# A change to a kernel

A Trainium2 kernel in raw Bass for eight cores. Each change is traced through the code before it is run; then its result is given, and at the end why.

## The inputs

From the reference program:

~~~python
kernel_name = 'mk_adj_preln_d1_adj_r2_325dd4'
~~~

The reference program's inputs, by name, type and shape, before any split over the cores:

~~~text
x: float32 [128, 120, 512]
adj: float32 [120, 120]
L0_gnn_W1: float32 [512, 128]
L0_gnn_b1: float32 [128]
L0_gnn_W2: float32 [128, 512]
L0_gnn_b2: float32 [512]
L0_gnn_g_w: float32 [128, 120]
L0_gnn_g_b: float32 [128]
L0_gnn_th_w: float32 [128, 120]
L0_gnn_th_b: float32 [128]
L0_gnn_ph_w: float32 [128, 120]
L0_gnn_ph_b: float32 [128]
L0_gnn_wo_w: float32 [120, 128]
L0_gnn_wo_b: float32 [120]
L0_gnn_bn_gamma: float32 [120]
L0_gnn_bn_beta: float32 [120]
L0_gnn_bn_mean: float32 [120]
L0_gnn_bn_var: float32 [120]
~~~

## The kernel

This version passes the check below. Parts that the changes do not touch are left out, as marked.

~~~python
from contextlib import ExitStack
import numpy as np
import concourse.bass as bass
from concourse import mybir
from concourse.alu_op_type import AluOpType as ALU
F32, F32R = mybir.dt.float32, mybir.dt.float32r
ACT = mybir.ActivationFunctionType
AX = mybir.AxisListType.X
P = 128
N, D, HID, CORES = 120, 512, 128, 8
BATCH = 128 // CORES
N1 = N + 1
# ... lines 13 to 16 left out
LEAF = 15
LEAF_AT = LEAF + 1
SCHEDULE = (("Lk X2", "S", "rS", "A1", "Ln dp", "", "", "c", "cL c2", "Lmax e2", "t3 rE", "dlt"),
            ("", "", "", "", "den", "", "", "rden", "ns", "o", "nf f o2", "thr X1 rc2"))
LATE = ("Lk", "X2")
SWEEPS = 48
# ... lines 23 to 25 left out
RUN = 15
RUNS = N // RUN
EPS = 2.0 ** -24
LN_EPS = 1e-5
BN_EPS = 1e-5
def shape_constants():
    p = np.arange(P)[:, None]
    n = np.arange(N)[None, :]
    parts = {
# ... lines 35 to 37 left out
        "last": np.broadcast_to(p == N - 1, (P, P)),
        "index": np.broadcast_to(n, (P, N)),
        "row": p,
        "frac": np.broadcast_to(np.arange(1, TRIED_MOST + 1)[None, :], (P, TRIED_MOST)),
# ... lines 42 to 50 left out
class Chain:
    def __init__(self, engine, sem):
        self.engine, self.sem, self.n = engine, sem, 0
    def mark(self, ins):
        self.n += 1
        ins.then_inc(self.sem, 1)
    def wait(self, back=0):
        if self.n > back:
            self.engine.wait_ge(self.sem, self.n - back)
    def link(self, ins):
        self.mark(ins)
        self.wait()
# ... lines 63 to 66 left out
def gnn_block(nc, x, adj, W1, b1, W2, b2, g_w, g_b, th_w, th_b, ph_w, ph_b, wo_w, wo_b,
              bn_gamma, bn_beta, bn_mean, bn_var, consts, out):
    _, at = shape_constants()
    with ExitStack() as ctx:
        def sb(name, *shape):
            return ctx.enter_context(nc.sbuf_tensor(name, list(shape), F32))
# ... lines 73 to 76 left out
        bank = [ctx.enter_context(nc.psum_tensor(f"bank{i}", [P, 512], F32)) for i in range(8)]
# ... lines 78 to 106 left out
        RXS = sb("RXS", P, 2, N)
        RPS = sb("RPS", P, 2, N)
        yv = sb("yv", P, STEPS)
        sq = sb("sq", P, STEPS)
        SG = sb("SG", P, STEPS)
        SB = sb("SB", P, STEPS)
        v1 = sb("v1", P, STEPS)
        rv = sb("rv", P, STEPS)
        nw = sb("nw", P, STEPS)
        xms = sb("xms", P, STEPS)
        colp = sb("colp", P, STEPS)
        cols = sb("cols", P, STEPS)
        xsb = sb("xsb", P, STEPS)
        gam = sb("gam", P, STEPS)
        gr = sb("gr", P, STEPS)
        q1 = sb("q1", P, STEPS)
        q2 = sb("q2", P, STEPS)
        k2 = sb("k2", P, STEPS)
        qg = sb("qg", P, STEPS)
        TR = sb("TR", 1, 2 * N + 1)
        T = sb("T", P, 2 * N + 1)
        QT = sb("QT", P, N)
        V = sb("V", P, STEPS)
        VL = sb("VL", P, STEPS)
        dg = sb("dg", P, 4)
        PW = sb("PW", P, 2, STEPS)
        PT = sb("PT", P, 2, STEPS)
        VT = sb("VT", P, N)
        WT = sb("WT", P, N)
        junk = sb("junk", 1, N)
        LT = sb("LT", P, 2 * LEAF + 1)
        lv = sb("lv", P, 4)
        lf = sb("lf", 1, 512)
        LR = sb("LR", 1, 2 * LEAF + 1)
        REC = sb("REC", 1, SWEEPS + 2, 32)
        RS = sb("RS", P, 32)
        RW = sb("RW", 1, 6, SWEEPS + 1)
        nF = sb("nF", 1, SWEEPS)
        PO = sb("PO", P, 2, SWEEPS)
        PB = sb("PB", P, 3, SWEEPS + 1)
        PK = sb("PK", P, 6, SWEEPS + 1)
        PC = sb("PC", P, 8)
        bi = sb("bi", P, 32)
        nE2 = sb("nE2", P, N)
        sg = sb("sg", P, TRIED_MOST)
        Qs = sb("Qs", P, N * TRIED_MOST)
        Qu = sb("Qu", P, LEAF * TRIED_LAST)
        Qc = sb("Qc", P, LEAF * TRIED_LAST)
        DD = sb("DD", P, 2, N)
        NE = sb("NE", P, 2, N)
        ZZ = sb("ZZ", P, RUN + 2, 2 * RUNS, 2)
        zt = sb("zt", P, 2 * RUNS, 2)
        zs_ = sb("zs_", P, 2, 2 * RUNS, 2)
        edge = sb("edge", P, 2, TRIED)
        RR = sb("RR", P, 2, RUNS)
        ry = sb("ry", P, 2, 2, 2)
        rr = sb("rr", P, 2)
        PP = sb("PP", P, RUN + 1, 2 * RUNS)
        rP = sb("rP", P, RUN + 1, 2 * RUNS)
        XB = sb("XB", P, 8, N + 2)
        rq = sb("rq", P, 2, TRIED_MOST)
        cnt = sb("cnt", P, TRIED_MOST)
# ... lines 169 to 174 stand in the diff
        st = sb("st", P, 2, 8)
        scr = sb("scr", P, D)
        rl = sb("rl", P, 2, D)
        rlT = sb("rlT", P, 2, DC, N)
        Y = sb("Y", P, BATCH * HID)
        yb = sb("yb", P, 2, HID)
        xres = sb("xres", P, 2, D)
        hT = sb("hT", P, 2, N)
        hTH = sbr("hTH", P, 2, N)
        hTL = sbr("hTL", P, 2, N)
        outA = sb("outA", P, D)
        outH = sbr("outH", P, 2, D)
        outL = sbr("outL", P, 2, D)
        psiH = sbr("psiH", P, 2, HALF)
        psiL = sbr("psiL", P, 2, HALF)
        w2H = sbr("w2H", P, D)
        w2L = sbr("w2L", P, D)
        fw = sb("fw", P, 3, HID)
        fwH = sbr("fwH", P, 3, HID)
        fwL = sbr("fwL", P, 3, HID)
        phP = sb("phP", P, 2, HALF)
        gP = sb("gP", P, 2, HALF)
        nmax = sb("nmax", P, 2, DC)
        ssum = sb("ssum", P, 2, DC)
        rsum = sb("rsum", P, 2, DC)
        pr = sb("pr", P, DC, HALF)
        prn = sb("prn", P, DC, HALF)
        prH = sbr("prH", P, 2, D)
        prL = sbr("prL", P, 2, D)
        gTH = sbr("gTH", P, 2, 2, N)
        gTL = sbr("gTL", P, 2, 2, N)
        res = sb("res", P, 2, D)
        s_adj = sem("adjacency_and_constants_loaded")
        s_w = sem("weights_loaded")
        s_v = sem("vector_step")
        s_setup = sem("setup_on_act")
        s_setp = sem("setup_on_pe")
        s_setv = sem("setup_on_dve")
        s_ls = sem("leaf_sign_ready")
        s_bn = sem("batch_norm_ready")
        s_w1 = sem("first_weights_scaled")
        s_x = sem("x_ready")
        s_dx = sem("x_dots")
        s_sq = sem("norm_ready")
        s_ax = sem("x_products")
        s_y = sem("y_ready")
        s_dy = sem("y_dots")
        s_rr = sem("pivot_dot")
        s_rv = sem("reciprocals_ready")
        s_sb = sem("norm_reciprocal_ready")
        s_gr = sem("factors_ready")
        s_xsb = sem("x_over_norm_ready")
        s_xms = sem("x_factor_ready")
        s_colp = sem("column_half_updated")
        s_col = sem("column_updated")
        s_pg = sem("p_ready")
        s_qg = sem("q_ready")
        s_row = sem("update_rows")
        s_xrow = sem("update_x_rows")
        s_rx = sem("x_rows_copied")
        s_Aq = sem("matrix_half_updated")
# ... lines 236 to 354 left out
        def _(dve):
            ch = Chain(dve, s_v)
            TS, TT, STT = dve.tensor_scalar, dve.tensor_tensor, dve.scalar_tensor_tensor
            def dot(acc, a, b):
                return dve.tensor_tensor_reduce(junk[0:1, 0:a.shape[-1]], a, b, 1.0, 0.0, ALU.mult, ALU.add, acc)
            def absolute(to, a):
                return STT(out=to, in0=a, scalar=-1.0, in1=a, op0=ALU.mult, op1=ALU.max)
# ... lines 362 to 375 left out
            ch.mark(dve.tensor_reduce(col[0:N, 0:1], A, AX, ALU.add))
            ch.link(TT(L1[0:N, :], A, ident[0:N, 0:N], ALU.mult))
            ch.link(dve.tensor_reduce(col[0:N, 1:2], L1[0:N, :], AX, ALU.add))
# ... lines 379 to 400 left out
            lo, w, wk, t0, t1 = (bi[:, i:i + 1] for i in range(5))
            lam, half = bi[:, 5:6], bi[:, 6:7]
            def shifted(q, n, tried):
                return q[:, 0:n * tried].rearrange("p (i k) -> p i k", k=tried)
            def by_shift(v, n, tried):
                return v.unsqueeze(2).broadcast_to([P, n, tried])
            def by_row(v, n, tried):
                return v.unsqueeze(1).broadcast_to([P, n, tried])
            def bisect(call, n, a, e, an):
                h = (n + 1) // 2
                rad, tmp = ev[:, 0, 0:n], ev[:, 1, 0:n]
                ch.mark(absolute(rad, e))
                ch.mark(absolute(tmp, an))
# ... lines 414 to 419 left out
                ch.mark(dve.tensor_reduce(t0, tmp, AX, ALU.max))
                ch.mark(TT(rad, a, rad, ALU.subtract))
                ch.wait()
                ch.link(dve.tensor_reduce(lo, rad, AX, ALU.min))
                ch.link(TS(lo, lo, -1e-5, None, ALU.add))
                ch.link(TT(w, t0, lo, ALU.subtract))
                ch.link(TS(w, w, 1.0 + 1e-6, 1e-5, ALU.mult, ALU.add))
                def counts(tried):
                    Q, r0, r1 = shifted(Qs, n, tried), rq[:, 0, 0:tried], rq[:, 1, 0:tried]
                    ch.link(TT(Q, by_shift(a, n, tried), by_row(sg[:, 0:tried], n, tried), ALU.subtract))
                    for i in range(1, h):
# ... lines 431 to 435 left out
                        ch.mark(dve.reciprocal(r0, Q[:, i - 1, :]))
                        if pair:
                            if i > 1:
                                ch.wait(back=1)
                            ch.mark(dve.reciprocal(r1, Q[:, j + 1, :]))
# ... lines 441 to 448 left out
                    ch.link(dve.reciprocal(r1, Q[:, h, :]))
# ... lines 450 to 452 left out
                    ch.link(dve.tensor_reduce(cnt[:, 0:tried], Q.rearrange("p i k -> p k i"), AX, ALU.add))
# ... lines 454 to 458 left out
                ch.link(TT(below, by_row(cnt[:, 0:TRIED_FIRST], N, TRIED_FIRST), by_shift(index, N, TRIED_FIRST), ALU.is_le))
                dve.tensor_reduce(CC[:, :], below, AX, ALU.add).then_inc(s_ind, 1)
                dve.wait_ge(s_cs, call)
                ch.link(TT(t1[0:N], bank[2][0:N, 0:1], wk[0:N], ALU.mult))
                ch.mark(TT(lo[0:N], lo[0:N], t1[0:N], ALU.add))
# ... lines 464 to 470 left out
                ch.mark(TS(sg[:, 0:TRIED], cnt[:, 0:TRIED], 0.0, None, ALU.is_le))
# ... lines 472 to 474 left out
                ch.mark(dve.tensor_reduce(t1, sg[:, 0:TRIED], AX, ALU.add))
                ch.wait(back=1)
                ch.mark(dve.tensor_reduce(bi[:, 14:16], edge[:, :, :], AX, ALU.max))
                ch.wait(back=1)
                ch.link(TT(t1, t1, wk, ALU.mult))
                ch.mark(TT(lo, lo, t1, ALU.add))
                ch.link(dve.tensor_copy(w, wk))
            def round_whole(n, a):
# ... lines 483 to 485 left out
                al, up, dn = (ev[:, i, 0:n] for i in range(3))
# ... lines 487 to 492 left out
                for i in range(1, n):
                    j = n - 1 - i
                    ch.wait(back=1)
                    ch.mark(dve.reciprocal(r0, Q[:, i - 1, :]))
                    ch.wait(back=1)
                    ch.mark(dve.reciprocal(r1, B[:, j + 1, :]))
# ... lines 499 to 506 left out
                ch.link(dve.tensor_reduce(count, K_.rearrange("p i k -> p k i"), AX, ALU.add))
                ch.link(TS(count, count, row_no, None, ALU.is_le))
                ch.link(dve.tensor_reduce(t1, count, AX, ALU.add))
                ch.link(TS(t1, t1, 1.0, None, ALU.max))
                ch.link(TS(count, number, t1, None, ALU.is_equal))
                ch.mark(dve.tensor_tensor_reduce(r0, count, shifts, 1.0, 0.0, ALU.mult, ALU.add, lam))
# ... lines 513 to 516 left out
                ch.mark(dve.tensor_reduce(dn, Q, AX, ALU.add))
                ch.wait(back=1)
                ch.mark(dve.tensor_reduce(up, B, AX, ALU.add))
                ch.mark(TS(al, a, lam, None, ALU.subtract))
                ch.wait(back=1)
                ch.mark(dve.reciprocal(ev[:, 4, 0:n - 1], dn[:, 0:n - 1]))
                ch.mark(dve.reciprocal(ev[:, 3, 1:n], up[:, 1:n]))
# ... lines 524 to 534 left out
            def factors(a, beside_products):
                ch.mark(TS(DD[:, 0, :], a, lam, None, ALU.subtract))
                ch.mark(TS(DD[:, 1, :], a[:, ::-1], lam, None, ALU.subtract))
                def at_(t, i):
                    return t.rearrange("p g (b i) -> p (g b) i", i=RUN)[:, :, i].unsqueeze(2).broadcast_to([P, 2 * RUNS, 2])
# ... lines 540 to 553 left out
                ends = ZZ[:, RUN:RUN + 2, :, :].rearrange("p i (g b) v -> p i g b v", g=2)
                ch.mark(dve.reciprocal(rr[:, :], ends[:, 0, :, 0, 0]))
                beside()
                ch.wait()
                ch.mark(STT(out=RR[:, :, 1], in0=rr[:, :], scalar=1e30, in1=ends[:, 1, :, 0, 0], op0=ALU.min, op1=ALU.mult))
                beside()
                ch.wait()
                for b in range(1, RUNS - 1):
                    ch.mark(TT(ry[:, 0, :, :], ends[:, :, :, b, 0], RR[:, :, b].unsqueeze(1).broadcast_to([P, 2, 2]), ALU.mult))
                    beside()
                    ch.wait()
                    ch.mark(TT(ry[:, 1, :, :], ry[:, 0, :, :], ends[:, :, :, b, 1], ALU.add))
                    beside()
                    ch.wait()
                    ch.mark(dve.reciprocal(rr[:, :], ry[:, 1, 0, :]))
# ... lines 569 to 573 left out
                by_run = RR[:, :, :].rearrange("p g b -> p (g b)").unsqueeze(1).broadcast_to([P, RUN + 1, 2 * RUNS])
                ch.link(TT(PP[:, :, :], ZZ[:, 1:RUN + 2, :, 0], by_run, ALU.mult))
                ch.link(STT(out=PP[:, :, :], in0=PP[:, :, :], scalar=0.0, in1=ZZ[:, 1:RUN + 2, :, 1], op0=ALU.add, op1=ALU.add))
                ch.link(dve.reciprocal(rP[:, :, :], PP[:, :, :]))
# ... lines 578 to 581 left out
                up, dn, ru, rd = (ev[:, i, 0:N] for i in range(1, 5))
# ... lines 583 to 585 left out
            def twisted(n, e, an, refine, al, ends_too):
                _, up, dn, ru, rd, z = (ev[:, i, 0:n] for i in range(6))
                ch.wait()
                gam, oh2 = ev[:, 6, 0:n], ev[:, 7, 0:n]
                cum = ev[:, 6, 1:n + 1]
                gs, yt, yb, Pd, Pu = (XB[:, i, 0:n] for i in range(5))
                FD, FU = XB[:, 5, 1:n + 1], XB[:, 6, 0:n]
                if ends_too:
                    ch.mark(dve.reciprocal(rd[:, n - 1:n], dn[:, n - 1:n]))
                    ch.mark(dve.reciprocal(ru[:, 0:1], up[:, 0:1]))
                ch.link(TT(gam, dn, up, ALU.add))
                ch.link(TT(gs, gam, al, ALU.subtract))
                ch.link(absolute(gam, gs))
                ch.link(dve.tensor_reduce(t0, gam, AX, ALU.min))
                ch.link(TS(oh2, gam, t0, None, ALU.is_le))
                ch.link(dve.tensor_tensor_scan(ev[:, 6, 1:n + 1], oh2, oh2, 0.0, ALU.max, ALU.max))
                ch.mark(dve.memset(ev[:, 6, 0:1], 0.0))
                ch.wait()
                ch.link(TT(oh2, oh2, ev[:, 6, 0:n], ALU.is_gt))
                ch.mark(dve.tensor_tensor_reduce(yt, oh2, gs, 1.0, 0.0, ALU.mult, ALU.add, t1))
# ... lines 606 to 608 left out
                ch.mark(STT(out=Pu, in0=Pu, scalar=t1, in1=ru, op0=ALU.mult, op1=ALU.mult))
                ch.wait(back=1)
                ch.mark(TS(Pd, Pd, t1, -1.0, ALU.mult, ALU.mult))
                ch.mark(STT(out=FU, in0=ru, scalar=-1.0, in1=e, op0=ALU.mult, op1=ALU.mult))
                ch.mark(STT(out=FD, in0=rd, scalar=-1.0, in1=an, op0=ALU.mult, op1=ALU.mult))
# ... lines 614 to 645 left out
                al = ev[:, 0, 0:n]
                ch.mark(TT(al, z, z, ALU.mult))
                ch.mark(dve.tensor_tensor_reduce(gs, z, zs[1], 1.0, 0.0, ALU.mult, ALU.add, bi[:, 11:12]))
                ch.wait(back=1)
                ch.link(dve.tensor_reduce(t0, al, AX, ALU.add))
                ch.mark(TT(t1, t1, bi[:, 11:12], ALU.mult))
                ch.mark(dve.reciprocal(bi[:, 12:13], t0))
                ch.wait()
                ch.link(STT(out=lam, in0=bi[:, 12:13], scalar=t1, in1=lam, op0=ALU.mult, op1=ALU.add))
            (S, Lmax, base, A1_, rS, dp, e2, t3, rE, d_l, dlt, sd, d_m, dd, root, den, rden, ns, lmin, e2s) = (
                lf[:, 400 + i:401 + i] for i in range(20))
            Ln, c_, cL, c2, o2, rc2, X1, X2, Lk, q1_, q2_, q3_ = (
# ... lines 658 to 661 left out
            def wide(v):
                return v.broadcast_to([1, LEAF])
# ... lines 664 to 668 left out
            def did(name, ins):
                lc.mark(ins)
# ... lines 671 to 673 left out
            def leaf_step(name, s):
                nf, f, thr = nF[:, s:s + 1], RW[:, 0, s:s + 1], RW[:, 1, s:s + 1]
# ... lines 676 to 679 left out
                elif name == "rS":
                    after("S")
                    did("rS", dve.reciprocal(rS, S))
# ... lines 683 to 685 left out
                elif name == "Lmax":
                    after("S")
                    did("Lmax", dve.tensor_reduce(Lmax, L, AX, ALU.max))
# ... lines 689 to 694 left out
                elif name == "c":
                    dve.wait_ge(s_dp, s + 1)
                    did("c", TT(c_, o_was, wide(dp), ALU.subtract))
                elif name == "cL":
                    after("c", "Ln")
                    did("cL", TT(cL, c_, Ln, ALU.mult))
                elif name == "c2":
                    after("c")
                    did("c2", TT(c2, c_, c_, ALU.mult))
                elif name == "e2":
                    after("cL")
                    did("e2", dot2(q1_, e2, cL, c_, init=1e-30))
# ... lines 707 to 710 left out
                elif name == "rE":
                    after("e2")
                    did("rE", dve.reciprocal(rE, e2))
# ... lines 714 to 719 left out
                elif name == "rden":
                    after("den")
                    did("rden", dve.reciprocal(rden, den))
# ... lines 723 to 731 left out
                elif name == "rc2":
                    after("o2")
                    did("rc2", dve.reciprocal(rc2, o2))
# ... lines 735 to 737 left out
                elif name == "f":
                    dve.wait_ge(s_ld, s + 1)
                    did("f", TT(f, dd, e2s, ALU.is_ge))
                elif name == "thr":
                    after("nf", "Lmax")
                    did("thr", TS(thr, nf, 1e30, Lmax, ALU.mult, ALU.add))
# ... lines 744 to 746 left out
                elif name == "Lk":
                    after("thr")
                    did("Lk", STT(out=Lk, in0=L, scalar=thr, in1=Ln, op0=ALU.is_lt, op1=ALU.mult))
# ... lines 750 to 758 left out
            def leaf_begin():
# ... lines 760 to 770 left out
                ch.link(TS(t0, LT[:, 2 * LEAF:2 * LEAF + 1], -1.0, None, ALU.mult))
                ch.link(TT(t0, t0, LT[:, 2 * LEAF:2 * LEAF + 1], ALU.min))
                ch.link(TT(La[:, LEAF - 1:LEAF], La[:, LEAF - 1:LEAF], t0, ALU.add))
# ... lines 774 to 776 left out
                twisted(LEAF, Le, Ln_, LEAF_REFINE, ev[:, 0, 0:LEAF], True)
                ch.mark(dve.tensor_copy(lv[:, 0:1], lam))
                ch.link(dve.reciprocal(t1, t0))
                ch.mark(TS(lv[:, 1:2], ev[:, 0, 0:1], t1, None, ALU.mult))
                TS(lv[:, 2:3], ev[:, 0, LEAF - 1:LEAF], t1, None, ALU.mult).then_inc(s_setv, 1)
# ... lines 782 to 784 left out
                ch.link(dve.tensor_reduce(lmin, LAM, AX, ALU.min))
# ... lines 786 to 790 left out
                did("S", dve.tensor_reduce(S, L0, AX, ALU.add))
            lc = Chain(dve, s_leaf)
            for k in range(STEPS):
# ... lines 794 to 819 left out
                dve.reciprocal(SB[0:m, c], SG[0:m, c]).then_inc(s_sb, 1)
                leaf_part(k, 2)
                ch.wait()
                dve.reciprocal(rv[0:m, c], v1[0:m, c]).then_inc(s_rv, 1)
# ... lines 824 to 826 left out
                ch.mark(TT(um[0:m], yv[0:m, c], SB[0:m, c], ALU.mult))
                dve.wait_ge(s_rv, k + 1)
                leaf_part(k, 4)
                if k > 0:
                    dve.wait_ge(s_col, k)
                ch.wait()
                ch.mark(TT(dm[0:n], cols[0:n, c] if k > 0 else A1[0:n, n:n + 1], um[0:n], ALU.subtract))
                leaf_part(k, 5)
                dve.wait_ge(s_dy, k + 1)
                ch.mark(STT(out=nw[0:m, c], in0=SB[0:m, c], scalar=xy[0:m, c], in1=y1[0:m, c],
                            op0=ALU.mult, op1=ALU.subtract))
                ch.wait(back=1)
                TT(F[0:n, 3 * k + 4:3 * k + 5], dm[0:n], rv[0:n, c], ALU.mult).then_inc(s_pg, 1)
                leaf_part(k, 6)
                ch.wait()
                dve.wait_ge(s_xms, k + 1)
                STT(out=x_(k + 1, n), in0=xms[0:n, c], scalar=nw[0:n, c], in1=um[0:n],
                    op0=ALU.mult, op1=ALU.add).then_inc(s_x, 1)
                leaf_part(k, 7)
                dve.wait_ge(s_rr, k + 1)
                ch.mark(STT(out=q1[0:m, c], in0=SG[0:m, c], scalar=r11[0:m, c], in1=y1[0:m, c],
                            op0=ALU.mult, op1=ALU.subtract))
                leaf_part(k, 8)
                ch.wait()
                ch.mark(TT(q2[0:m, c], q1[0:m, c], nw[0:m, c], ALU.add))
                leaf_part(k, 9)
                ch.wait()
                dve.wait_ge(s_gr, 2 * k + 2)
                ch.mark(STT(out=k2[0:m, c], in0=q2[0:m, c], scalar=-1.0, in1=gr[0:m, c], op0=ALU.mult, op1=ALU.mult))
                leaf_part(k, 10)
                ch.wait()
                dve.wait_ge(s_pg, k + 1)
                STT(out=qg[0:n, c], in0=x_(k, n), scalar=k2[0:n, c], in1=F[0:n, 3 * k + 4:3 * k + 5],
                    op0=ALU.mult, op1=ALU.add).then_inc(s_qg, 1)
                leaf_part(k, 11)
            lc.wait()
            dve.memset(RW[:, 2:6, :], 0.0).then_inc(s_rd, 1)
            a, e = T[:, 0:N], T[:, N:2 * N]
            ch.mark(dve.tensor_copy(TR[0:1, N + 1:N + 1 + STEPS], SG[0:1, :]))
            ch.mark(TT(TR[0:1, 1:1 + STEPS], SB[0:1, :], SB[0:1, :], ALU.mult))
            ch.mark(dve.tensor_copy(TR[0:1, 2 * N - 1:2 * N], x_(STEPS, 1)))
            dve.wait_ge(s_A, STEPS)
            ch.mark(dve.tensor_copy(TR[0:1, N - 1:N], A1[0:1, 0:1]))
            dve.wait_ge(s_end, 1)
            ch.mark(dve.tensor_copy(TR[0:1, 0:1], bank[3][0:1, 16:17]))
            ch.wait(back=3)
            ch.link(TT(TR[0:1, 1:1 + STEPS], TR[0:1, 1:1 + STEPS], xy[0:1, :], ALU.mult))
            TS(TR[0:1, 0:N], TR[0:1, 0:N], 1.0, None, ALU.add).then_inc(s_T, 1)
            X = F[:, 3:3 + 3 * STEPS].rearrange("p (k g) -> p k g", g=3)[0:N, :, 0]
            ch.mark(TT(V[0:N, :], X, SB[0:N, :], ALU.mult))
            ch.wait()
            TT(V[0:N, :], ident[0:N, 1:N - 1][:, ::-1], V[0:N, :], ALU.subtract).then_inc(s_V, 1)
            dve.wait_ge(s_T, 2)
            ch.link(dve.tensor_copy(T[:, :], bank[3][:, 0:2 * N + 1]))
            VV = bank[2][0:STEPS, 0:STEPS]
            dve.wait_ge(s_G, 1)
            ch.link(TT(VL[0:STEPS, :], VV, ident[0:STEPS, 0:STEPS], ALU.mult))
            ch.link(dve.tensor_reduce(dg[0:STEPS, 0:1], VL[0:STEPS, :], AX, ALU.add))
            ch.link(dve.reciprocal(dg[0:STEPS, 1:2], dg[0:STEPS, 0:1]))
            ch.link(TS(dg[0:STEPS, 2:3], dg[0:STEPS, 1:2], -2.0, None, ALU.mult))
            STT(out=PW[0:STEPS, 0, :], in0=VV, scalar=dg[0:STEPS, 2:3], in1=above[0:STEPS, 0:STEPS],
# ... lines 888 to 894 stand in the diff
                yield
                lc.wait()
                lc.mark(TT(rows_[:, 4], rows_[:, 4], fr, ALU.subtract))
                yield
                lc.wait()
                lc.mark(TS(act_, rows_[:, 4], LEAF - 2.5, None, ALU.is_lt))
                yield
                lc.wait()
                lc.mark(TT(aa, act_, fr, ALU.mult))
                yield
                lc.wait()
                TT(aa, act_, aa, ALU.subtract).then_inc(s_lp, 1)
                yield
                yield
                yield
                dve.wait_ge(s_lq, 1)
                lc.mark(dve.tensor_copy(PO[0:LEAF, :, :], bank[5][0:LEAF, 0:128].rearrange("p (g s) -> p g s", g=2)[:, :, 0:SWEEPS]))
                yield
                lc.mark(dve.tensor_copy(PB[0:LEAF, :, 0:SWEEPS],
                                        bank[6][0:LEAF, 0:3 * (SWEEPS + 1)].rearrange("p (g s) -> p g s", g=3)[:, :, 0:SWEEPS]))
                yield
                oT, LT_ = PO[0:LEAF, 0, :], PO[0:LEAF, 1, :]
                thrB, aaB, actB = (PB[0:LEAF, i, 0:SWEEPS] for i in range(3))
                keep, fac, neg, oW = (PK[0:LEAF, i, 0:SWEEPS] for i in range(4))
                latest, Wx = PK[0:LEAF, 4, :], PK[0:LEAF, 5, :]
                lc.wait()
                lc.mark(TT(keep, LT_, thrB, ALU.is_lt))
                yield
                lc.mark(TT(fac, oT, oT, ALU.mult))
                yield
                lc.mark(dve.tensor_tensor_scan(latest[:, 0:SWEEPS][:, ::-1], aaB[:, ::-1], aaB[:, ::-1], 0.0, ALU.max, ALU.max))
                yield
                lc.wait(back=1)
                lc.mark(STT(out=keep, in0=actB, scalar=0.5, in1=keep, op0=ALU.is_lt, op1=ALU.max))
                yield
                lc.mark(STT(out=fac, in0=fac, scalar=-1.0, in1=aaB, op0=ALU.add, op1=ALU.mult))
                yield
                lc.wait(back=2)
                lc.mark(STT(out=neg, in0=latest[:, 1:SWEEPS + 1], scalar=-1.0, in1=aaB, op0=ALU.add, op1=ALU.mult))
                yield
                lc.wait(back=1)
                lc.mark(STT(out=fac, in0=fac, scalar=1.0, in1=keep, op0=ALU.add, op1=ALU.mult))
                yield
                lc.mark(dve.tensor_reduce(PC[0:LEAF, 1:2], keep, AX, ALU.min))
                yield
                lc.wait(back=2)
                lc.mark(dve.tensor_tensor_reduce(oW, neg, oT, 1.0, 0.0, ALU.mult, ALU.add, PC[0:LEAF, 2:3]))
                yield
                lc.mark(dve.tensor_copy(Wx[:, 0:1], lv[0:LEAF, 1:2]))
                yield
                SEG = SWEEPS // 4
                def ratios(g):
                    part = slice(g * SEG, (g + 1) * SEG)
                    lc.mark(dve.tensor_tensor_scan(oW[:, part], fac[:, part], fac[:, part], 1.0, ALU.mult, ALU.bypass))
                def weights(g):
                    part = slice(g * SEG, (g + 1) * SEG)
                    TS(Wx[:, g * SEG + 1:(g + 1) * SEG + 1], oW[:, part], Wx[:, g * SEG:g * SEG + 1], None,
                       ALU.mult).then_inc(s_lp, 1)
                for g in range(4):
                    lc.wait()
                    ratios(g)
# ... lines 956 to 961 left out
                    lc.mark(dve.reciprocal(PC[0:LEAF, 4:5], bank[5][0:LEAF, 128:129]))
# ... lines 963 to 992 left out
                lc.mark(TS(WG, WG, 0.0, -2.0, ALU.is_gt, ALU.mult))
# ... lines 994 to 1001 left out
                lc.mark(dve.tensor_tensor_scan(RW[:, 5, 0:SWEEPS], WG, WG, 1.0, ALU.mult, ALU.bypass))
# ... lines 1003 to 1009 left out
                lc.mark(dve.tensor_reduce(SW, Wk, AX, ALU.add))
                yield
                lc.mark(dve.tensor_reduce(Lmax, Wk, AX, ALU.max))
                yield
                lc.wait()
                lc.mark(dve.reciprocal(rSW, SW))
                yield
                lc.mark(STT(out=oh, in0=Wk, scalar=Lmax, in1=LAM, op0=ALU.is_ge, op1=ALU.mult))
# ... lines 1018 to 1021 left out
                lc.mark(dve.tensor_reduce(base, oh, AX, ALU.max))
# ... lines 1023 to 1027 left out
                lc.mark(dot(A1, o, Wk))
# ... lines 1029 to 1034 left out
                yield
                lc.mark(TS(d_l, dp, base, None, ALU.add))
                yield
                lc.wait()
                lc.mark(TT(cL, c, Wk, ALU.mult))
                yield
                lc.mark(TT(d_m, Ls, d_l, ALU.subtract))
                yield
                lc.wait()
                lc.mark(dot2(q, e2u, cL, c))
                yield
                lc.wait()
                lc.mark(TS(e2, e2u, rSW, None, ALU.mult))
                yield
                lc.mark(TT(bneg, d_l, d_m, ALU.is_ge))
                yield
                lc.mark(TS(d_m, d_m, lmin, None, ALU.add))
                yield
                lc.mark(TS(d_l, d_l, lmin, None, ALU.add))
                yield
                lc.wait()
                lc.mark(STT(out=dd, in0=d_m, scalar=EPS * EPS, in1=d_l, op0=ALU.mult, op1=ALU.mult))
                yield
                lc.wait()
                lc.mark(absolute(dd, dd))
                yield
                lc.wait()
                lc.mark(TT(nz, e2, dd, ALU.is_gt))
                yield
                lc.mark(TS(cs, cs, 0.0, None, ALU.is_lt))
                yield
                lc.wait()
                lc.mark(dot2(q, nneg, cs, MSK))
                yield
                lc.wait()
                lc.mark(TS(nneg, nneg, -1.0, None, ALU.add))
                yield
                lc.wait()
                lc.mark(TT(nneg, nneg, nneg, ALU.mult))
                yield
                lc.wait()
                lc.mark(TS(nneg, nneg, -0.5, Gs, ALU.add, ALU.mult))
                yield
                lc.wait()
                lc.mark(TS(fac, nneg, 0.0, 2.0, ALU.is_ge, ALU.mult))
                yield
                lc.wait()
                lc.mark(TS(fac, fac, bneg, -1.0, ALU.mult, ALU.add))
                yield
                lc.wait()
                lc.mark(TS(fac, fac, -1.0, None, ALU.add))
                yield
                lc.wait()
                lc.mark(TS(fac, fac, nz, 1.0, ALU.mult, ALU.add))
                yield
                lc.wait()
                dve.tensor_tensor(lf[:, 500:501], sgnS, fac, ALU.mult).then_inc(s_ls, 1)
                yield
                yield
                yield
                dve.wait_ge(s_tb, 2)
                lc.mark(dve.tensor_copy(sgn[0:N, 120:121], bank[3][0:N, 0:1]))
# ... lines 1097 to 1103 stand in the diff
            ch.wait(back=2)
            ch.mark(TS(is_low, is_high, 0.5, None, ALU.mult))
            ch.wait()
# ... lines 1107 to 1119 stand in the diff
            ch.link(TS(below_, below_, -2.0, 1.0, ALU.mult, ALU.add))
            ch.mark(STT(out=middle, in0=below_, scalar=step_, in1=centre, op0=ALU.mult, op1=ALU.add))
# ... lines 1122 to 1238 stand in the diff
                op1=ALU.add).then_inc(s_setv, 1)
            dve.wait_ge(s_setp, 4)
            dve.tensor_copy(U[0:N, :], bank[1][0:N, 0:N]).then_inc(s_setv, 1)
            dve.wait_ge(s_setp, 5)
            ch.mark(dve.tensor_copy(fw[0:N1, 2, 0:N], bank[5][0:N1, 0:N]))
            ch.mark(dve.tensor_copy(woU[:, :], bank[5][:, 128:128 + N]))
            ch.wait(back=1)
            ch.mark(upper(fwH[0:N1, 2, 0:N], fw[0:N1, 2, 0:N]))
            ch.wait()
            lower(fwL[0:N1, 2, 0:N], fw[0:N1, 2, 0:N], fwH[0:N1, 2, 0:N]).then_inc(s_fold, 1)
            def keep_out(b, par):
                dve.wait_ge(s_omm, b + 1)
                if b >= 1:
                    dve.wait_ge(s_ol, b)
                TT(outA[0:N, :], bank[1][0:N, :], b2_all[0:N, :], ALU.add).then_inc(s_o, 1)
                if b >= 2:
                    dve.wait_ge(s_fa, b - 1)
                dve.wait_ge(s_o, b + 1)
                upper(outH[0:N1, par, :], outA[0:N1, :]).then_inc(s_oh, 1)
            def lower_h(b, par):
                dve.wait_ge(s_h, b + 1)
                lower(hTL[:, par, :], hT[:, par, :], hTH[:, par, :]).then_inc(s_hl, 1)
            def lower_psi_g(b, par):
                dve.wait_ge(s_ps, b + 1)
                lower(psiL[0:N1, par, :], bank[2][0:N1, 0:HALF], psiH[0:N1, par, :]).then_inc(s_psl, 1)
                dve.wait_ge(s_gt, b + 1)
                lower(gTL[:, par, :, :], bank[3][:, 0:2 * N].rearrange("p (m n) -> p m n", m=2),
                      gTH[:, par, :, :]).then_inc(s_gtl, 1)
            def pool_phi(b, par):
                dve.wait_ge(s_phmm, b + 1)
                if b >= 2:
                    dve.wait_ge(s_gtmm, b - 1)
                dve.tensor_reduce(phP[:, par, :], bank[2][:, :].rearrange("p (m t) -> p m t", t=2),
                                  AX, ALU.max).then_inc(s_ph, 1)
            def pool_g(b, par):
                dve.wait_ge(s_gmm, b + 1)
                dve.tensor_reduce(gP[:, par, :], bank[3][:, :].rearrange("p (m t) -> p m t", t=2),
                                  AX, ALU.max).then_inc(s_g, 1)
            def scores_max(b, par):
                dve.wait_ge(s_fmm, b + 1)
                for h in range(2):
                    dve.tensor_reduce(nmax[:, par, 2 * h:2 * h + 2],
                                      bank[4 + h][:, :].rearrange("p (c m) -> p c m", c=2),
                                      AX, ALU.max, negate=True).then_inc(s_mx, 1)
            def sums(b, par):
                dve.wait_ge(s_exp, DC * (b + 1))
                dve.reciprocal(rsum[:, par, :], ssum[:, par, :]).then_inc(s_rs, 1)
            def lower_probs(b, par):
                for m in range(2):
                    dve.wait_ge(s_pt, 2 * b + m + 1)
                    lower(prL[:, m, :], bank[6 + m][:, :], prH[:, m, :]).then_inc(s_ptl, 1)
            def residual(b, par):
                dve.wait_ge(s_fin, b + 1)
                dve.wait_ge(s_xr[par], 8 * (b + 2 - par))
                if b >= 2:
                    dve.wait_ge(s_st[par], 8 * (b - par))
                TT(res[0:N, par, :], bank[0][0:N, :], xres[0:N, par, :], ALU.add).then_inc(s_res, 1)
            def turn(b, par, more=True):
                pool_phi(b, par)
                if b >= 1:
                    sums(b - 1, 1 - par)
# ... lines 1300 to 1320 left out
        def _(act):
# ... lines 1322 to 1344 left out
            def leaf_entries(s):
                act.wait_ge(s_lb, 2 * s + 1)
                act.activation(d_m, dlt, ACT.Identity, scale=2.0, bias=d_l).then_inc(s_lm, 1)
                act.activation(e2s, e2, ACT.Copy, scale=EPS ** -2)
                act.wait_ge(s_lm, s + 1)
                act.activation(dd, d_m, ACT.Abs, scale=d_l).then_inc(s_ld, 1)
            for k in range(STEPS):
# ... lines 1352 to 1355 left out
                turned = 0 <= s < SWEEPS and half_ == 1
                if k >= 1:
                    p_term(k - 1)
                if turned:
# ... lines 1360 to 1362 left out
                if turned:
# ... lines 1364 to 1435 left out
            act.activation(bi[:, 7:8], bi[:, 3:4], ACT.Sqrt).then_inc(s_setup, 1)
# ... lines 1437 to 1486 left out
        def _(pool):
            pool.memset(bi[:, 8:9], -0.5).then_inc(s_pool, 1)
            pool.memset(bi[:, 9:10], -1.0 / D).then_inc(s_pool, 1)
            pool.memset(bi[:, 10:11], D * LN_EPS).then_inc(s_pool, 1)
            pool.memset(bi[:, 13:14], BN_EPS).then_inc(s_pool, 1)
            pool.wait_ge(s_pool, POOL0)
            pool.wait_ge(s_setv, 1)
            pool.tensor_tensor(col[0:N, 7:8], col[0:N, 3:4], bi[0:N, 8:9], ALU.pow).then_inc(s_setup, 1)
# ... lines 1495 to 1544 left out
            def ln(b, par):
# ... lines 1546 to 1548 left out
                pool.tensor_tensor(st[0:N, par, 1:2], st[0:N, par, 0:1], bi[0:N, 9:10],
                                   ALU.mult).then_inc(s_ymean, 1)
                pool.wait_ge(s_ysq, b + 1)
                pool.tensor_tensor(st[0:N, par, 3:4], st[0:N, par, 2:3], bi[0:N, 10:11],
# ... lines 1553 to 1556 left out
                pool.tensor_tensor(st[0:N, par, 5:6], st[0:N, par, 3:4], bi[0:N, 8:9],
# ... lines 1558 to 1563 left out
            pool.tensor_tensor(bnw[0:N, 0:1], var, bi[0:N, 13:14], ALU.add).then_inc(s_bn, 1)
            pool.tensor_tensor(bnw[0:N, 3:4], bias, mean, ALU.subtract).then_inc(s_bn, 1)
            pool.wait_ge(s_bn, 1)
            pool.tensor_tensor(bnw[0:N, 2:3], bnw[0:N, 0:1], bi[0:N, 8:9], ALU.pow).then_inc(s_bn, 1)
# ... lines 1568 to 1573 left out
            def normalise(b, par):
# ... lines 1575 to 1577 left out
                for c in range(0, DC, DC // 2):
                    half_ = slice(c, c + DC // 2)
                    pool.tensor_tensor(prn[:, half_, :], pr[:, half_, :],
                                       rsum[:, par, half_].unsqueeze(2).broadcast_to([P, DC // 2, HALF]),
# ... lines 1582 to 1607 left out
        def _(pe):
# ... lines 1609 to 1617 left out
            def spread(v, n):
                return v.broadcast_to([v.shape[0], n])
# ... lines 1620 to 1746 left out
            z, lam = ev[0:N, 5, 0:N], bi[0:N, 5:6]
            pe.wait_ge(s_setv, 5)
            pe.transpose(bank[1][0:N, 0:N], z, ident[0:N, 0:N]).then_inc(s_ur, 1)
            mm(bank[7][:, 0:1], last[0:N, :], lam, start=True, stop=True).then_inc(s_lam, 1)
# ... lines 1751 to 1878 left out
~~~

## The check

Each version is built for the chip and then run in the instruction-level simulator with its race detector on. The run must end, and the outputs must be finite and agree with the reference within bounds. A version can fail by a data race, a semaphore race, a deadlock, NaN or inf, wrong values, a read of memory that it has not written, or a refusal by the build. The simulator fills memory that was never written with NaN and refuses most reads of bytes that still belong to an earlier tile.

## Change 1, to the kernel above

~~~diff
--- before.py
+++ after.py
@@ -169,6 +169,7 @@
         CC = sb("CC", P, N)
         ev = sb("ev", P, 8, N + 2)
         sgn = sb("sgn", P, 128)
+        sx = sb("sx", P, 72)
         Yt = sb("Yt", P, N)
         U = sb("U", P, N)
         xin = sb("xin", P, 2, D)
@@ -888,7 +889,30 @@
                 op0=ALU.mult, op1=ALU.mult).then_inc(s_L, 1)
             a, e, an = T[:, 0:N], T[:, N:2 * N], T[:, N + 1:2 * N + 1]
             bisect(2, N, a, e, an)
+            al, z = ev[:, 0, 0:N], ev[:, 5, 0:N]
+            zc, ac, ec, eN = (v.rearrange("p (c i) -> p c i", i=LEAF) for v in (z, a, e, an))
+            E, c_, chosen, nD, ndef, sg7, aE7 = (sgn[:, 16 + 7 * i:23 + 7 * i] for i in range(7))
+            dAB, zAB, ia, wv = (sx[:, 14 * i:14 * i + 14].rearrange("p (g i) -> p g i", g=2) for i in range(4))
+            reach = sx[:, 56:66]
+            c00, c01, rz, thr = (sx[:, 66 + i:67 + i] for i in range(4))
             def leaf_signs():
+                lc.mark(dve.tensor_copy(E, ec[:, 1:8, 0]))
+                yield
+                lc.mark(dve.memset(reach, 0.0))
+                yield
+                lc.wait(back=1)
+                lc.mark(absolute(aE7, E))
+                yield
+                lc.mark(TS(c_, E, 0.0, 2.0, ALU.is_ge, ALU.mult))
+                yield
+                lc.wait(back=1)
+                lc.mark(TT(dAB[:, 0, :], ac[:, 0:7, LEAF - 1], aE7, ALU.subtract))
+                yield
+                lc.mark(TT(dAB[:, 1, :], ac[:, 1:8, 0], aE7, ALU.subtract))
+                yield
+                lc.wait(back=2)
+                lc.mark(TS(c_, c_, -1.0, None, ALU.add))
+                yield
                 rows_ = RW[:, :, 0:SWEEPS]
                 fr, act_, aa = rows_[:, 0], rows_[:, 3], rows_[:, 2]
                 lc.mark(dve.tensor_tensor_scan(RW[:, 4, 0:SWEEPS], fr, fr, 0.0, ALU.add, ALU.bypass))
@@ -1097,7 +1121,7 @@
                 yield
             signs = leaf_signs()
             runs_begin()
-            is_low, is_high, centre, quarter, reach, step_, middle, move, below_ = (bi[:, i:i + 1] for i in range(14, 23))
+            is_low, is_high, centre, quarter, reach_, step_, middle, move, below_ = (bi[:, i:i + 1] for i in range(14, 23))
             ch.mark(TT(is_high, is_high, is_low, ALU.subtract))
             ch.mark(TS(quarter, w, 0.25, None, ALU.mult))
             ch.mark(STT(out=centre, in0=w, scalar=0.5, in1=lo, op0=ALU.mult, op1=ALU.add))
@@ -1107,13 +1131,13 @@
             ch.mark(STT(out=lam, in0=is_low, scalar=w, in1=centre, op0=ALU.mult, op1=ALU.add))
             ch.mark(TT(is_high, is_high, is_high, ALU.mult))
             ch.wait()
-            ch.mark(STT(out=reach, in0=is_high, scalar=1.0, in1=quarter, op0=ALU.add, op1=ALU.mult))
+            ch.mark(STT(out=reach_, in0=is_high, scalar=1.0, in1=quarter, op0=ALU.add, op1=ALU.mult))
             ch.mark(STT(out=step_, in0=is_high, scalar=-1.0, in1=quarter, op0=ALU.add, op1=ALU.mult))
             factors(a, False)
             negative = rP.rearrange("p i b -> p (i b)")[:, 0:N]
             ch.wait()
             ch.mark(TS(negative, ev[:, 2, 0:N], 0.0, None, ALU.is_lt))
-            ch.mark(TT(reach, reach, reach, ALU.mult))
+            ch.mark(TT(reach_, reach_, reach_, ALU.mult))
             ch.wait(back=1)
             ch.link(dve.tensor_reduce(below_, negative, AX, ALU.add))
             ch.link(TS(below_, below_, row_no, None, ALU.is_le))
@@ -1122,117 +1146,83 @@
             twisted(N, e, an, REFINE[0], DD[:, 0, :], False)
             ch.link(TT(move, lam, middle, ALU.subtract))
             ch.link(TT(below_, move, move, ALU.mult))
-            ch.link(STT(out=move, in0=below_, scalar=reach, in1=move, op0=ALU.is_le, op1=ALU.mult))
+            ch.link(STT(out=move, in0=below_, scalar=reach_, in1=move, op0=ALU.is_le, op1=ALU.mult))
             ch.link(TT(lam, move, middle, ALU.add))
             factors(a, True)
             for _ in signs:
                 pass
             twisted(N, e, an, REFINE[1], DD[:, 0, :], False)
-            al, z = ev[:, 0, 0:N], ev[:, 5, 0:N]
             TS(half, t0, 0.5, None, ALU.mult).then_inc(s_setv, 1)
             dve.wait_ge(s_setv, 5)
-            ch.mark(dve.tensor_reduce(sgn[:, 0:8], al.rearrange("p (c i) -> p c i", i=LEAF), AX, ALU.add))
+            in_half = {}
+            def done(name, ins):
+                ch.mark(ins)
+                in_half[name] = ch.n
+            def need(*names):
+                dve.wait_ge(s_v, max(in_half[name] for name in names))
             ch.wait()
-            ch.mark(dve.tensor_tensor_scan(sgn[:, 8:16], sgn[:, 0:8], sgn[:, 0:8], 0.0, ALU.add, ALU.bypass))
-            zc = z.rearrange("p (c i) -> p c i", i=LEAF)
-            ac = a.rearrange("p (c i) -> p c i", i=LEAF)
-            ec = e.rearrange("p (c i) -> p c i", i=LEAF)
-            eN = an.rearrange("p (c i) -> p c i", i=LEAF)
-            inA, E, zA, zB, c_, aE7, dA, dB, ndef, sg7, rz, thr = (sgn[:, 16 + 7 * i:23 + 7 * i] for i in range(12))
-            ch.wait()
-            ch.mark(TS(inA, sgn[:, 8:15], half, None, ALU.is_gt))
-            ch.mark(dve.tensor_copy(E, ec[:, 1:8, 0]))
-            ch.wait()
-            ch.mark(absolute(aE7, E))
-            ch.mark(TS(c_, E, 0.0, 2.0, ALU.is_ge, ALU.mult))
-            ch.wait()
-            ch.mark(TS(c_, c_, -1.0, None, ALU.add))
-            ch.wait()
-            ch.mark(TT(c_, c_, zc[:, 1:8, 0], ALU.mult))
-            ch.wait()
-            ch.mark(TT(c_, c_, zc[:, 0:7, LEAF - 1], ALU.add))
-            ch.wait()
-            ch.mark(TT(zA, ec[:, 0:7, LEAF - 1], zc[:, 0:7, LEAF - 2], ALU.mult))
-            ch.mark(TT(zB, eN[:, 1:8, 0], zc[:, 1:8, 1], ALU.mult))
-            ch.mark(TT(dA, ac[:, 0:7, LEAF - 1], aE7, ALU.subtract))
-            ch.mark(TT(dB, ac[:, 1:8, 0], aE7, ALU.subtract))
-            ch.wait()
-            ch.mark(TS(dA, dA, lam, None, ALU.subtract))
-            ch.mark(TS(dB, dB, lam, None, ALU.subtract))
-            ch.wait()
-            ch.mark(dve.reciprocal(dA, dA))
-            ch.mark(dve.reciprocal(dB, dB))
-            ch.wait()
-            ch.mark(TT(zA, zA, dA, ALU.mult))
-            ch.mark(TT(zB, zB, dB, ALU.mult))
-            ch.wait()
-            ch.mark(TT(zA, zA, zB, ALU.subtract))
-            ch.wait()
-            ch.mark(TT(zA, zA, inA, ALU.mult))
-            ch.wait()
-            ch.mark(TT(zA, zA, zB, ALU.add))
-            ch.wait()
-            ch.mark(absolute(zA, zA))
-            ch.mark(absolute(zB, c_))
-            ch.wait()
-            ch.mark(TT(zA, zA, zB, ALU.max))
+            done("gaps", TS(dAB, dAB, lam, None, ALU.subtract))
+            done("masses", dve.tensor_reduce(sgn[:, 0:8], al.rearrange("p (c i) -> p c i", i=LEAF), AX, ALU.add))
+            done("ends_A", TT(zAB[:, 0, :], ec[:, 0:7, LEAF - 1], zc[:, 0:7, LEAF - 2], ALU.mult))
+            need("gaps")
+            done("rgaps", dve.reciprocal(dAB, dAB))
+            done("ends_B", TT(zAB[:, 1, :], eN[:, 1:8, 0], zc[:, 1:8, 1], ALU.mult))
+            need("masses")
+            done("mass", dve.tensor_tensor_scan(sgn[:, 8:16], sgn[:, 0:8], sgn[:, 0:8], 0.0, ALU.add, ALU.bypass))
+            done("turned", TT(c_, c_, zc[:, 1:8, 0], ALU.mult))
+            need("rgaps", "ends_B")
+            done("ends", TT(zAB, zAB, dAB, ALU.mult))
+            need("mass")
+            done("inA", TS(ia[:, 0, :], sgn[:, 8:15], half, None, ALU.is_gt))
+            need("turned")
+            done("sum", TT(c_, c_, zc[:, 0:7, LEAF - 1], ALU.add))
+            need("ends")
+            done("differ", TT(chosen, zAB[:, 0, :], zAB[:, 1, :], ALU.subtract))
+            need("inA")
+            done("nA", TS(ia[:, 1, :], ia[:, 0, :], -1.0, 1.0, ALU.mult, ALU.add))
+            need("differ")
+            done("masked", TT(chosen, chosen, ia[:, 0, :], ALU.mult))
+            done("first", TS(c00, z[:, 0:1], 0.0, 2.0, ALU.is_ge, ALU.mult))
+            need("masked")
+            done("chosen", TT(chosen, chosen, zAB[:, 1, :], ALU.add))
+            need("first")
+            done("first", TS(c00[0:N], c00[0:N], -1.0, sgn[0:N, 120:121], ALU.add, ALU.mult))
+            need("sum")
+            done("size", absolute(dAB[:, 0, :], c_))
+            need("chosen")
+            done("larger", absolute(chosen, chosen))
+            need("larger")
+            done("larger", TT(chosen, chosen, dAB[:, 0, :], ALU.max))
+            done("sign", TS(sg7, c_, 0.0, -0.5, ALU.is_ge, ALU.add))
             dve.wait_ge(s_setup, 2)
-            ch.wait()
-            ch.mark(dve.reciprocal(rz[:, 0:1], bi[:, 7:8]))
-            ch.mark(TT(zA, zA, aE7, ALU.mult))
-            ch.wait()
-            ch.mark(TS(zA, zA, rz[:, 0:1], 2.0 ** 0.5, ALU.mult, ALU.mult))
+            done("rz", dve.reciprocal(rz, bi[:, 7:8]))
+            need("larger")
+            done("weight", TT(chosen, chosen, aE7, ALU.mult))
             dve.wait_ge(s_lam, 1)
-            ch.wait()
-            ch.mark(TS(thr[:, 0:1], bank[7][:, 0:1], 8.0 * EPS, None, ALU.mult))
-            ch.wait()
-            ch.mark(TS(ndef, zA, thr[:, 0:1], None, ALU.is_gt))
-            ch.mark(TS(sg7, c_, 0.0, -2.0, ALU.is_ge, ALU.mult))
-            ch.wait()
-            ch.mark(TS(sg7, sg7, 1.0, None, ALU.add))
-            reach, nA, d1, nD = (sgn[:, 100 + 0:107], zA, zB, dA)
-            ch.wait()
-            ch.mark(dve.memset(reach, 0.0))
-            ch.mark(TS(nA, inA, -1.0, 1.0, ALU.mult, ALU.add))
-            ch.mark(TS(nD, ndef, -1.0, 1.0, ALU.mult, ALU.add))
-            ch.wait()
-            ch.mark(dve.memset(reach[:, 3:4], 1.0))
-            ch.wait()
-            ch.mark(TT(d1[:, 0:1], reach[:, 3:4], nD[:, 3:4], ALU.mult))
-            ch.wait()
-            ch.mark(TT(reach[:, 1:2], d1[:, 0:1], inA[:, 3:4], ALU.mult))
-            ch.mark(TT(reach[:, 5:6], d1[:, 0:1], nA[:, 3:4], ALU.mult))
-            ch.wait()
-            ch.mark(TT(d1[:, 0:1], reach[:, 1:2], nD[:, 1:2], ALU.mult))
-            ch.wait()
-            ch.mark(TT(reach[:, 0:1], d1[:, 0:1], inA[:, 1:2], ALU.mult))
-            ch.mark(TT(reach[:, 2:3], d1[:, 0:1], nA[:, 1:2], ALU.mult))
-            ch.wait()
-            ch.mark(TT(d1[:, 0:1], reach[:, 5:6], nD[:, 5:6], ALU.mult))
-            ch.wait()
-            ch.mark(TT(reach[:, 4:5], d1[:, 0:1], inA[:, 5:6], ALU.mult))
-            ch.mark(TT(reach[:, 6:7], d1[:, 0:1], nA[:, 5:6], ALU.mult))
-            ch.wait()
-            ch.mark(TT(sg7, sg7, ndef, ALU.mult))
-            ch.wait()
-            ch.mark(TT(sg7, sg7, reach, ALU.mult))
-            ch.wait()
-            ch.mark(dve.tensor_reduce(t0, sg7, AX, ALU.add))
-            ch.wait()
-            ch.mark(TS(c_[:, 0:1], z[:, 0:1], 0.0, 2.0, ALU.is_ge, ALU.mult))
-            ch.mark(TT(c_[:, 1:2], reach[:, 0:1], nD[:, 0:1], ALU.mult))
-            ch.wait()
-            ch.mark(TS(c_[:, 0:1], c_[:, 0:1], -1.0, None, ALU.add))
-            ch.mark(TT(c_[:, 1:2], c_[:, 1:2], inA[:, 0:1], ALU.mult))
-            lc.wait()
-            ch.wait()
-            ch.link(TT(c_[0:N, 0:1], c_[0:N, 0:1], sgn[0:N, 120:121], ALU.mult))
-            ch.link(TT(c_[0:N, 0:1], c_[0:N, 0:1], c_[0:N, 1:2], ALU.mult))
-            ch.link(TT(t0[0:N], t0[0:N], c_[0:N, 0:1], ALU.add))
-            ch.link(TT(t1, t0, t0, ALU.mult))
-            ch.link(TS(t1, t1, -1.0, 1.0, ALU.mult, ALU.add))
-            ch.link(TT(t0[0:N], t0[0:N], t1[0:N], ALU.add))
-            ch.link(TT(t0[0:N], t0[0:N], rz[0:N, 0:1], ALU.mult))
+            done("thr", TS(thr, bank[7][:, 0:1], bi[:, 7:8], 8.0 * EPS * 0.5 ** 0.5, ALU.mult, ALU.mult))
+            need("thr")
+            done("nD", TS(nD, chosen, thr, None, ALU.is_le))
+            done("ndef", TS(ndef, chosen, thr, None, ALU.is_gt))
+            need("nD")
+            done("wv", TT(wv, ia, nD.unsqueeze(1).broadcast_to([P, 2, 7]), ALU.mult))
+            done("sign", TT(sg7, sg7, ndef, ALU.mult))
+            need("wv")
+            done("r02", TS(reach[:, 0:4:2], wv[:, :, 1], wv[:, 0, 3:4], None, ALU.mult))
+            done("r46", TS(reach[:, 4:8:2], wv[:, :, 5], wv[:, 1, 3:4], None, ALU.mult))
+            done("r15", dve.tensor_copy(reach[:, 1:9:4], wv[:, :, 3]))
+            need("r02")
+            done("c01", TT(c01, reach[:, 0:1], wv[:, 0, 0:1], ALU.mult))
+            need("r15")
+            done("dot", dve.tensor_tensor_reduce(sg7, sg7, reach[:, 0:7], 1.0, 0.0, ALU.mult, ALU.add, t0))
+            need("c01")
+            done("c01", TT(c01[0:N], c01[0:N], c00[0:N], ALU.mult))
+            need("c01")
+            done("t0", STT(out=t0[0:N], in0=t0[0:N], scalar=-2.0, in1=c01[0:N], op0=ALU.mult, op1=ALU.add))
+            need("t0")
+            done("t0", TS(t0[0:N], t0[0:N], 0.0, 2.0, ALU.is_ge, ALU.mult))
+            need("t0", "rz")
+            done("t0", TS(t0[0:N], t0[0:N], -1.0, rz[0:N], ALU.add, ALU.mult))
+            need("t0")
             TS(dgs[0:N, :], ident[0:N, 0:N], t0[0:N], None, ALU.mult).then_inc(s_setv, 1)
             dve.wait_ge(s_ur, 4)
             STT(out=uiT[0:N, :], in0=bank[2][0:N, 0:N], scalar=t0[0:N], in1=ident[0:N, 0:N], op0=ALU.mult,
~~~

### Trace

1. The hunks in order.
- New SBUF tensor `sx` of [128, 72], 288 bytes per partition.
- `al, z`, the four 15-wide views, seven 7-wide slices of `sgn` from column 16, and `dAB, zAB, ia, wv, reach, c00, c01, rz, thr` in `sx` are now named before `leaf_signs`.
- `leaf_signs` gains seven marked instructions on `lc`. They write `E`, `reach`, `aE7`, `c_` and both halves of `dAB`.
- The `bi` column called `reach` becomes `reach_` at all of its printed uses.
- The tail that computes `t0` is rewritten. `done` and `need` count on `s_v`. The explicit `lc.wait()` and most `ch.wait()` go, and so does `memset(reach[:, 3:4], 1.0)`.

2. Layout. `dAB` is `sx` 0:14, `zAB` 14:28, `ia` 28:42, `wv` 42:56, `reach` 56:66, and the scalars 66 to 69. All lie below 72. In `sgn`, `E` is 16:23, `c_` 23:30, `chosen` 30:37, `nD` 37:44, `ndef` 44:51, `sg7` 51:58 and `aE7` 58:65. Columns 0:16 hold the masses and 120 holds the leaf sign. Nothing overlaps.

3. Names. Does rebinding `c_` early break `leaf_step`, which reads `c_`? The printed steps run inside `for k in range(STEPS)`, before this point. The slices for `reach_` keep the same `bi` columns, and `reach_` is used in both later expressions. Whether a left-out line of `leaf_signs` rebinds one of the new names is not visible.

4. Prefix on `lc`, numbered relatively: `E` 1, memset 2, wait for 1, `aE7` 3, `c_` 4, wait for 3, `dAB` 5 and 6, wait for 4, `c_` again 7. Each read is covered. Later `lc.wait()` calls in the generator cover 5, 6 and 7 before the tail reads them. `T` is complete through `ch.link(dve.tensor_copy(T[:, :], ...))`.

5. Was the dropped `lc.wait()` needed for `sgn[0:N, 120:121]`? Its copy is the last mark of `leaf_signs`. After it come the whole of `twisted(..., REFINE[1], ...)` with many links, the `half` instruction, and `dve.wait_ge(s_setv, 5)`. The Trainium skill's PSUM page gives VectorE as a strict FIFO queue. Its VectorE page warns that a direct same-engine successor can read stale data, and measured one intervening operation as enough. Here later instructions have themselves been waited for. The earlier passing read of `x_(STEPS, 1)` likewise follows waits on later `s_v` marks with no printed `s_x` wait. This closes.

6. Tail, first part, with `gaps` = 1:
- `masses` 2, `ends_A` 3, wait 1, `rgaps` 4, `ends_B` 5, wait 2, `mass` 6, `turned` 7.
- Wait 5, `ends` 8, wait 6, `inA` 9, wait 7, `sum` 10, wait 8, `differ` 11.
- Wait 9, `nA` 12, wait 11, `masked` 13, `first` 14, wait 13, `chosen` 15, wait 14, `first` 16.
- Wait 10, `size` 17, wait 15, `larger` 18, wait 18, `larger` 19, `sign` 20.
Every operand is covered. `size` overwrites `dAB[:, 0, :]` only after `ends` has read it.

7. Threshold. The old test was `chosen * rz * 2**0.5 > 8 EPS * lam`. The new one is `chosen > lam * bi7 * 8 EPS * 0.5**0.5`, with `rz = 1 / bi7`. These agree for a positive norm, apart from rounding. `thr` takes one PSUM tensor and an SBUF scalar, and GpSimd is not involved. `t0` is overwritten only at `dot`, after the `s_setup` wait.

8. Waits around `ndef`. `rz` 21, `weight` 22, `thr` 23, wait 23, `nD` 24, `ndef` 25, wait 24, `wv` 26, `sign` 27. Instruction 27 reads `ndef`, yet the latest wait is for 24. Elsewhere a distance of two is fenced with `wait(back=1)`, for example before `upper(fwH[0:N1, 2, 0:N], ...)`. So this read has no explicit semaphore wait. `wv` lies between the two, which is the separation that the skill's measurement found sufficient, though that is not a guarantee. It is a possible race report and stays open.

9. Shapes of the reach writes. `reach[:, 0:4:2]` names 0 and 2, fed by `wv[:, :, 1]` times `wv[:, 0, 3:4]`. `reach[:, 4:8:2]` names 4 and 6. `reach[:, 1:9:4]` names 1 and 5, fed by `wv[:, :, 3]`. All are two elements per partition and match the old tree for those six nodes. `dot` follows `need("r15")`, which covers `sign` 27 too.

10. Who writes `reach[:, 3]`, the root? The old code zeroed all of `reach` and then executed `memset(reach[:, 3:4], 1.0)`. The new code has only `memset(reach, 0.0)` in `leaf_signs`. The three strided writes miss index 3. So `reach[:, 3]` is 0 when `dot` reads `reach[:, 0:7]`.

11. Case by hand: the central coupling is above the threshold, so `ndef[3] = 1` and `nD[3] = 0`.
- `wv[:, :, 3]` is 0, so nodes 1 and 5 are 0, and 0, 2, 4 and 6 are 0 too.
- Old: `reach[3] = 1`, so the sum is `sg7[3]`, either +1 or -1.
- New: every product is 0, so `t0 = 0`. `c01` is 0 because `reach[0] = 0`.
- `(0 >= 0) * 2 - 1` is +1, so the factor is always `+rz`.
When `c_[3] >= 0` the old factor was `-rz`. The new sign is then opposite.

12. Does the scale change hide this? `sg7` is now plus or minus 0.5 with reversed sign, and `-2.0` restores it. The leaf case with `c01` also agrees. The constant cannot restore a term multiplied by zero. The result goes into `dgs` and `uiT`, finite but with wrong signs for eigenvectors whose sign is decided at the root.

13. Weighing. The missing 1 at the root is certain on every schedule and gives finite wrong eigenvector signs in ordinary spectra. The `ndef` read is the rival, since a strict race detector would stop there first, but an intervening operation separates writer and reader. The forecast is wrong values, with a data race as the main alternative.

Verdict before the run: it gives wrong values (chance of passing: 3 in 100).

### Result

The version failed with a data race.

~~~text
RaceCondition: Single-core race (core 0)
READ(sgn) without proper synchronization with prior op WRITE(sgn) which is DVE instruction #4478, but this READ is only synchronized with DVE instructions through #4477.
Prior Instruction I-9274 : DVE TensorScalarPtr out=[dt.float32@sgn_set+44:[[128, 128], [1, 7]]] in=[dt.float32@sgn_set+30:[[128, 128], [1, 7]], dt.float32@sx_set+69:[[72, 128], [1, 1]]] op0=AluOpType.is_gt reverse0=False op1=AluOpType.bypass reverse1=False apply_transpose=False is_tensor_scalar_addr=False is_scalar_tensor_tensor=False is_tensor_tensor_scan=False negate_second_output=False  update:S[vector_step]++1
Current Instruction I-9277 : DVE TensorTensor out=[dt.float32@sgn_set+51:[[128, 128], [1, 7]]] in=[dt.float32@sgn_set+51:[[128, 128], [1, 7]], dt.float32@sgn_set+44:[[128, 128], [1, 7]]] op=AluOpType.mult  update:S[vector_step]++1
~~~

## Trying a fix

Step 8 found it: WRITE #4478 is its `ndef` (`sgn+44`, I-9274), the READ I-9277 its `sign`; `need("nD")` covers only #4477. `need("ndef")` must stand before that product. Steps 10 to 12's root, `reach[:, 3]`, must also be 1, so the memset fills with 1.0.

~~~diff
--- before.py
+++ after.py
@@ -899,5 +899,5 @@
                 lc.mark(dve.tensor_copy(E, ec[:, 1:8, 0]))
                 yield
-                lc.mark(dve.memset(reach, 0.0))
+                lc.mark(dve.memset(reach, 1.0))
                 yield
                 lc.wait(back=1)
@@ -1206,4 +1206,5 @@
             need("nD")
             done("wv", TT(wv, ia, nD.unsqueeze(1).broadcast_to([P, 2, 7]), ALU.mult))
+            need("ndef")
             done("sign", TT(sg7, sg7, ndef, ALU.mult))
             need("wv")
~~~

The wait covers instruction 25 of the tail before 27 reads it, and 25 is already issued, so it cannot deadlock. Indices 0, 1, 2, 4, 5 and 6 are overwritten before `dot`; index 3 keeps 1, and 7 to 9 are never read. No count or space changes. The later reads through `dgs` each follow a sufficient `need`. What remains is a later fault in left-out lines or a rounding difference at the threshold. Chance of passing: 90 in 100.

The patched version passed the check.

The run confirms that both hunks together pass the check; neither was run alone, so it does not prove that the 0 at the root would fail. The added wait cures the ordering fault, with no more order than the read needs. It gives up only freedom between `ndef` and `sign`; the change's named waits stay. The printed tail shows no other unfenced read. The patched version was not run on a chip.

## Why change 1 failed

The detector's rule comes from its message: a same-engine read after write on VectorE needs a wait or an explicit drain that covers the writer, for example a wait for its own mark or for that of a later instruction on the engine. Queue order and an instruction in between do not count. The VectorE page reports that AWS's compiler likewise treats such a read as needing a semaphore. Before the change, `ch.wait()` stood between the write of `ndef` and its multiply into `sg7`.

For a chip the harm is unclear. The VectorE page measured stale reads for directly consecutive instructions, and one intervening operation removed them. Here `wv` intervenes, but that is no guarantee.

The trace in hindsight. Step 8 found the exact pair, then left it open. Step 13 discounted it because "an intervening operation separates writer and reader". That applied a finding about silicon to a detector that follows semaphores. The printed code gave the sign: step 8 itself noted that the passing code fences a distance of two with `wait(back=1)`. The race is met when `sign` executes, before `dot` and before any output is compared, so it ranked first.

Step 5 closed the dropped `lc.wait()` partly on the same ground of an intervening operation. The patched version does not restore that wait and passes, so the closure held in the check; the part that rests on later instructions having been waited for is the sound one. The recounted waits of step 6 hold.

Steps 10 to 12, on the root `reach[:, 3]` staying 0, hold by the code. The failing run stopped before any value was compared, and no run tested that fault alone.

To carry over. When blanket waits are replaced by waits on named marks, compare for each operand the writer's mark number with the highest number waited for. One short, where no explicit drain and no other wait (such as one for a later instruction of the engine) covers the writer, is a race to the detector on the same engine too, here VectorE, even with another instruction between, and it is met before any comparison of values.
